# A change to a kernel

A Trainium2 kernel in raw Bass. Each change is traced through the code before it is run; then its result is given, and at the end why.

## The inputs

From the reference program:

~~~python
kernel_name = 'mk_decoder_preln_d2_seqx_r4_e1f229'
~~~

The reference program's inputs, by name, type and shape:

~~~text
x: float32 [8, 512, 256]
ctx_1024: float32 [8, 64, 256]
mask_Bx1xSxS2_bk1: bool [8, 1, 512, 64]
L0_attn_w_q: float32 [256, 1024]
L0_attn_w_k: float32 [256, 1024]
L0_attn_w_v: float32 [256, 1024]
L0_attn_w_proj: float32 [1024, 256]
L0_attn_b_proj: float32 [256]
L0_attn_ln_gamma: float32 [256]
L0_attn_ln_beta: float32 [256]
L0_xattn_Wq: float32 [256, 256]
L0_xattn_bq: float32 [256]
L0_xattn_Wk: float32 [256, 256]
L0_xattn_bk: float32 [256]
L0_xattn_Wv: float32 [256, 256]
L0_xattn_bv: float32 [256]
L0_ffn_W1: float32 [8, 1024, 256]
L0_ffn_b1: float32 [8, 1024]
L0_ffn_W2: float32 [8, 256, 1024]
L0_ffn_b2: float32 [8, 256]
L1_attn_gate_norm_w: float32 [256]
L1_attn_gate_in_norm_w: float32 [256]
L1_attn_gate_w: float32 [8, 256]
L1_attn_gp_norm_w: float32 [8, 256]
L1_attn_gp_w: float32 [8, 1024, 256]
L1_attn_dp_norm_w: float32 [8, 512]
L1_attn_dp_w: float32 [8, 256, 512]
L1_xattn_Wq: float32 [256, 256]
L1_xattn_bq: float32 [256]
L1_xattn_Wk: float32 [256, 256]
L1_xattn_bk: float32 [256]
L1_xattn_Wv: float32 [256, 256]
L1_xattn_bv: float32 [256]
L1_xattn_Wo: float32 [256, 256]
L1_xattn_bo: float32 [256]
L1_ffn_w1: float32 [1024, 256]
L1_ffn_b1: float32 [1024]
L1_ffn_w2: float32 [256, 1024]
L1_ffn_b2: float32 [256]
~~~

## The kernel

This version passes the check below. Parts that the changes do not touch are left out, as marked.

~~~python
from contextlib import ExitStack
import numpy as np
import concourse.bass as bass
from concourse import mybir
F32 = mybir.dt.float32
F16 = mybir.dt.float16
BF16 = mybir.dt.bfloat16
I32 = mybir.dt.int32
U32 = mybir.dt.uint32
U8 = mybir.dt.uint8
ALU = mybir.AluOpType
ACT = mybir.ActivationFunctionType
AX = mybir.AxisListType
# ... lines 14 to 16 left out
P = 128
B, S, D = 8, 512, 256
TT = S // P
NT = B * TT
DC = D // P
SK = 64
ROUND = 1.5 * 2.0 ** 23
RSQRT_SEED = float(0x5F3759DF)
# ... lines 25 to 27 left out
        self.X = self.sb("X", [P, NT + TT, D], F32)
        self.ident = self.sb("ident", [P, P], F32)
        self.ident16 = self.sb("ident16", [P, P], BF16)
        self.ones_row = self.sb("ones_row", [1, P], F32)
        self.row_stats, self.mean_var = self.sb("row_stats", [P, NT, 6], F32), self.sb("mean_var", [P, NT, 2], F32)
        self.ps = ctx.enter_context(nc.psum_tensor("ps", [P, 8, 512], F32))
    def sb(self, name, shape, dt, ctx=None):
        return (ctx or self.ctx).enter_context(self.nc.sbuf_tensor(name, shape, dt))
    def sem(self, name, ctx=None):
        return (ctx or self.ctx).enter_context(self.nc.semaphore(name))
# ... lines 38 to 42 left out
    def __init__(self, core, ctx, tag, eps, tiles=TT):
        self.core, self.eps = core, eps
# ... lines 45 to 47 left out
        self.half = core.sb(f"{tag}_half", [P, tiles], F32, ctx)
        self.rstd = core.sb(f"{tag}_rstd", [P, tiles], F32, ctx)
        self.tmp = core.sb(f"{tag}_tmp", [P, tiles], F32, ctx)
# ... lines 51 to 67 left out
def rsqrt(nc, dve, out, value, half, tmp, steps=range(3)):
    if 0 in steps:
        nc.vector.tensor_scalar(tmp.bitcast(I32), value.bitcast(I32), 1, None, ALU.arith_shift_right)
        nc.vector.tensor_scalar(half, value, -0.5, None, ALU.mult)
        dve.drain()
        nc.vector.tensor_scalar(out.bitcast(I32), tmp.bitcast(I32), -1.0, RSQRT_SEED, ALU.mult, ALU.add)
        dve.drain()
    for _ in steps:
        nc.vector.tensor_tensor(tmp, out, out, ALU.mult)
        dve.drain()
        nc.vector.tensor_tensor(tmp, tmp, half, ALU.mult)
        dve.drain()
        nc.vector.scalar_tensor_tensor(out=out, in0=tmp, scalar=1.5, in1=out, op0=ALU.add, op1=ALU.mult)
        dve.drain()
# ... lines 82 to 91 left out
        self.core, self.n = core, n
        self.most = core.sb(f"{tag}_most", [n, 1], F32, ctx)
        self.row = core.sb(f"{tag}_row", [n, P], F32, ctx)
        self.all, self.columns = core.ps[:, back, 0:n], core.ps[0:n, there, 0:P]
        self.ready, self.turned, self.spread, self.done = (
            core.sem(f"{tag}_{what}", ctx) for what in ("ready", "turned", "spread", "done"))
    def turn(self, pe, column):
        nc, ident = self.core.nc, self.core.ident
# ... lines 100 to 103 left out
        nc, ident = self.core.nc, self.core.ident
# ... lines 105 to 123 left out
        made = core.sem("constants_made")
# ... lines 125 to 141 left out
def self_attention(core, x, w_q, w_k, w_v, w_proj, b_proj, gamma, beta):
    nc, X, ps, ident = core.nc, core.X, core.ps, core.ident
# ... lines 144 to 152 left out
    with ExitStack() as ctx:
        sb = lambda name, shape, dt=F32: core.sb(f"a_{name}", shape, dt, ctx)
        sem = lambda name: core.sem(f"a_{name}", ctx)
        lasting = lambda name: core.sem(f"a_{name}")
        wq, wk, wv = (sb(n, [P, 2, DC, HH], F16) for n in ("wq", "wk", "wv"))
        wp = sb("wp", [P, HC, D])
        bias, gam, bet = (sb(n, [P, D]) for n in ("bias", "gam", "bet"))
        peak, peak_all = sb("peak", [P, 3]), sb("peak_all", [P, 3])
        power, up, down = sb("power", [P, 3], I32), sb("up", [P, 3], I32), sb("down", [P, 3], I32)
# ... lines 162 to 207 left out
        ROW, ST, AV, JOB = 0, 2, 5, 6
# ... lines 209 to 271 left out
                def turn_rows(c, bank):
                    take(bank)
                    for t in range(TT):
                        last = nc.tensor.transpose(ps[:, JOB + bank, t * P:(t + 1) * P], xn[:, t, c * P:(c + 1) * P], ident[:])
                    last.then_inc(job_act, 1)
# ... lines 277 to 308 left out
                def rows(c, pair):
                    s = c % 2
                    if pair == 0:
                        pe.wait_ge(qd_loaded[s], 16 * 2)
                        pe.sem_inc(qd_loaded[s], -(16 * 2))
                    pe.wait_ge(row_taken, 1)
                    pe.sem_inc(row_taken, -1)
                    for j in (2 * pair, 2 * pair + 1):
                        last = nc.tensor.matmul(ps[:, ROW + j % 2, :], qd[:, s, j, :], qk[:, s, K_HI, :], start=True, stop=True)
                    last.then_inc(row_full, 1)
# ... lines 319 to 815 left out
        self.core, self.bank = core, bank
# ... lines 817 to 822 left out
    def rows(self, dve, b):
        ln, X = self.ln, self.core.X
        ln.statistics(dve, lambda t: X[:, b * TT + t, :])
        ln.inverse_root(dve)
        self.normalise(dve, b)
# ... lines 828 to 842 left out
        nc, ps, bank = self.core.nc, self.core.ps, self.bank if bank is None else bank
# ... lines 844 to 855 left out
class GateRows:
    E, K = 8, 2
    SEQUENCES = (3, B - 3)
    TILES = tuple(TT * n for n in SEQUENCES)
    ROOM_T = max(TILES)
    def __init__(self, core, routes, ctx):
        self.core, self.slot, self.share = core, routes.slot, routes.share
        sb = lambda name, shape, dt=F32: core.sb(f"gate_{name}", shape, dt, ctx)
        sem = lambda name: core.sem(f"gate_{name}", ctx)
        E, K, T = self.E, self.K, self.ROOM_T
        self.ROOM = min(int(512 * 1.5), NT * P // E)
        self.ROWS = E * self.ROOM
        assert K == routes.K and self.ROWS == routes.ROWS
        self.outbox = routes.outbox
        self.inbox = core.nc.dram_tensor("expert_in", (self.ROWS, D), F32, kind="Internal").ap()
        self.u = sb("u", [P, NT, D])
        self.logits = sb("logits", [P, NT, E])
        self.probs, self.hot, self.before = (sb(n, [P, T, E]) for n in ("probs", "hot", "before"))
# ... lines 874 to 881 left out
        self.made, self.less_top, self.powers = sem("made"), sem("less_top"), sem("powers")
# ... lines 883 to 887 left out
        first = sum(self.TILES[:h])
# ... lines 889 to 951 left out
        nc, ps, N = self.core.nc, self.core.ps, self.TILES[h] * self.E
# ... lines 953 to 956 left out
        nc, ps, E, n = self.core.nc, self.core.ps, self.E, self.TILES[h]
        N = n * E
        place, before, hot, sums = (x[:, 0:n] for x in (self.place, self.before, self.hot, self.sums))
# ... lines 960 to 970 left out
        last = nc.vector.tensor_tensor(place, before, upto_count, ALU.add)
# ... lines 972 to 994 left out
        tiles = self.tiles(h)
# ... lines 996 to 1000 left out
def middle(core, gate, context, w_q, b_q, w_k, b_k, w_v, b_v, w_1, b_1, w_2, b_2, gate_norm, gate_in_norm, gate_w):
    nc, X, ps, ident, ident16 = core.nc, core.X, core.ps, core.ident, core.ident16
# ... lines 1003 to 1005 left out
    FC = F // P
    BANKS, EARLY = 8, 6
    E = gate.E
# ... lines 1009 to 1011 left out
    CHOICE = [sum(gate.SEQUENCES[:h + 1]) - 1 + GATES for h in range(EARLY_PARTS)]
    ps16 = lambda i: ps[:, i, :].bitcast(BF16)
    with ExitStack() as ctx:
        sb = lambda name, shape, dt=F32: core.sb(f"c_{name}", shape, dt, ctx)
        sbf = lambda name, shape, dt=F32: core.sb(f"f_{name}", shape, dt, ctx)
        sem = lambda name: core.sem(f"c_{name}", ctx)
        lasting = lambda name: core.sem(f"c_{name}")
# ... lines 1019 to 1022 left out
        peak, step, per_step = (sb(n, [P, 3]) for n in ("peak", "step", "per_step"))
# ... lines 1024 to 1041 left out
        bias = sbf("bias", [P, 2, DC])
# ... lines 1043 to 1045 left out
        square, root_half, root_tmp, root = (sbg(n, [P, 4, TT]) for n in ("square", "root_half", "root_tmp", "root"))
# ... lines 1047 to 1059 left out
        up, minus_up = sbg("up", [P, 1]), sbg("minus_up", [P, 1])
# ... lines 1061 to 1063 left out
        v_ready, squared, per_made, u_made, zeros_made = (semg(n) for n in ("v_ready", "squared", "per_made", "u_made", "zeros_made"))
        r_made, r_turned, r_out, gates_full = (semg(n) for n in ("r_made", "r_turned", "r_out", "gates_full"))
# ... lines 1066 to 1112 left out
        with nc.Block() as block:
# ... lines 1114 to 1169 left out
                def turn_rows(src, bank, done):
                    for t in range(TT):
                        last = nc.tensor.transpose(ps[:, bank, t * P:(t + 1) * P], src(t), ident[:])
                    last.then_inc(done, 1)
                def rows(b, c, bank):
                    if c == 0:
                        pe.wait_ge(rows_made, 1)
                        pe.sem_inc(rows_made, -1)
                    take(bank)
                    turn_rows(lambda t: xn[:, t, c * P:(c + 1) * P], bank, rows_turned)
# ... lines 1180 to 1430 left out
                def rows_turned_out(c, bank):
                    act.wait_ge(rows_turned, 1)
                    act.sem_inc(rows_turned, -1)
                    nc.scalar.activation(xnT[:, c, :], ps[:, bank, :], ACT.Copy).then_inc(free[bank], 1)
                    act.drain().then_inc(rows_out, 1)
# ... lines 1436 to 1586 left out
            def _(dve):
# ... lines 1588 to 1590 left out
                def less_maximum(bank):
                    dve.wait_ge(sc_full, 1)
                    dve.sem_inc(sc_full, -1)
                    rows = ps[:, bank, 0:TT * SK].rearrange("p (t k) -> p t k", k=SK)
# ... lines 1595 to 1599 left out
                def seed(value, half, tmp, root):
# ... lines 1601 to 1718 left out
                dve.drain().then_inc(over.ready, 1)
                dve.wait_ge(gate_loaded, 16 * 3)
                nc.vector.tensor_reduce(gw_sum[0:E, :], gw[:], AX.X, ALU.add, apply_absolute_value=True).then_inc(gw_part, 1)
# ... lines 1722 to 1793 left out
class Routes:
    def __init__(self, core, ctx):
        self.core = core
        self.K = 2
        self.ROWS = NT * P
        self.outbox = core.nc.dram_tensor("expert_out", (self.ROWS + 1, D), F32, kind="Internal").ap()
# ... lines 1800 to 1806 left out
    def choose(self, pool, b, first=False):
# ... lines 1808 to 1819 left out
    def add(self, dve, b, choices=range(2)):
# ... lines 1821 to 1832 left out
def experts(core, routes, gate, up_norm, up_w, down_norm, down_w):
    nc, X, ps, ident, ident16 = core.nc, core.X, core.ps, core.ident, core.ident16
    E, I, K = 8, 512, 2
    ROOM = min(int(I * 1.5), NT * P // E)
    ROWS = E * ROOM
    assert ROOM == gate.ROOM
    inbox, outbox = gate.inbox, gate.outbox
    RT = ROOM // P
    assert RT == TT
    O = 2 * I
    OC, IC = O // P, I // P
    ps16 = lambda i: ps[:, i, :].bitcast(BF16)
    with ExitStack() as outer:
        upT = core.sb("m_upT", [P, E, DC, O], BF16, outer)
        downT = core.sb("m_downT", [P, E, IC, D], BF16, outer)
        w_mean = core.sb("m_w_mean", [P, E, 2], F32, outer)
# ... lines 1849 to 1852 left out
        def load(sp, e, j):
            sp.dma_start(x_in[:, j], inbox[e * ROOM:(e + 1) * ROOM, :].rearrange("(t p) d -> p t d", p=P)).then_inc(x_loaded[j], 16)
        with ExitStack() as ctx:
            sb = lambda name, shape, dt=F32: core.sb(f"g_{name}", shape, dt, ctx)
            sem = lambda name: core.sem(f"g_{name}", ctx)
            lasting = lambda name: core.sem(f"g_{name}")
            junk = sb("junk", [P, OC * D], BF16)
            BUFFERS = 3
            W_UP, W_ALL = OC * D, OC * D + DC * I
            stage = [sb(f"stage{j}", [P, W_ALL]) for j in range(BUFFERS)]
            up = [w[:, 0:W_UP].rearrange("p (c h) -> p c h", h=D) for w in stage]
# ... lines 1864 to 1871 left out
            with nc.Block() as block:
                @block.sync
                def _(sp):
                    for e in range(E):
# ... lines 1876 to 1879 left out
                        sp.dma_start(up[j], up_w[e].rearrange("(c p) h -> p c h", p=P)).then_inc(w_loaded[j], 16)
# ... lines 1881 to 1888 left out
                def _(pool):
# ... lines 1890 to 1893 left out
                def _(act):
                    gate.power(act, REST)
                    def magnitudes(e):
# ... lines 1897 to 1899 left out
                        for i, w in enumerate((up[j], down[j])):
                            flat = w.rearrange("p c n -> p (c n)")
                            nc.scalar.activation(junk[:, 0:flat.shape[1]], flat, ACT.Abs, accum_out=w_sum[:, j, i:i + 1])
                            act.drain()
                        act.drain().then_inc(w_part, 1)
                    def turned_out(e):
                        for i in range(3):
# ... lines 1907 to 1909 left out
                            nc.scalar.activation(dst, ps16(TURNED + i), ACT.Copy).then_inc(w_out, 1)
# ... lines 1911 to 1917 left out
                def _(pe):
# ... lines 1919 to 1922 left out
                    def turn(e):
# ... lines 1924 to 1928 left out
                        for m in range(DC):
                            for c in range(OC):
                                last = nc.tensor.transpose(ps16(TURNED + m)[:, c * P:(c + 1) * P],
                                                           w3[:, c * D + m * P:c * D + (m + 1) * P], ident16[:])
                            last.then_inc(w_turned, 1)
                        for c in range(IC):
                            for m in range(DC):
                                at = OC * D + m * I + c * P
                                last = nc.tensor.transpose(ps16(TURNED + DC)[:, c * D + m * P:c * D + (m + 1) * P], w3[:, at:at + P], ident16[:])
# ... lines 1938 to 1951 left out
                def _(dve):
# ... lines 1953 to 1956 left out
                    for e in range(E):
# ... lines 1958 to 1960 left out
                        mean = w_mean[:, e, :]
                        for i, n in enumerate((O * D, D * I)):
# ... lines 1963 to 1967 left out
                        parts = ((0, up[j], slice(0, W_UP)), (1, down[j], slice(W_UP, W_ALL)))
                        flat = lambda w: w.rearrange("p c n -> p (c n)")
                        for i, w, part in parts:
                            nc.vector.tensor_scalar(below[:, part], flat(w), minus_half_w[:, i:i + 1], None, ALU.is_lt)
                        dve.drain()
                        if e:
                            dve.wait_ge(w3_used, 1)
                            dve.sem_inc(w3_used, -1)
                        for i, w, part in parts:
                            nc.vector.scalar_tensor_tensor(out=w3[:, part], in0=flat(w), scalar=half_w[:, i:i + 1], in1=below[:, part],
                                                           op0=ALU.is_gt, op1=ALU.subtract)
                        dve.drain().then_inc(w_round, 1)
                        dve.drain().then_inc(w_used, 1)
                    dve.wait_ge(w3_used, 1)
                    dve.sem_inc(w3_used, -1)
        with ExitStack() as ctx:
# ... lines 1984 to 2029 stand in the diff
                def _(pool):
                    def weigh_rows(e):
                        pool.wait_ge(x_loaded[e % 2], 16)
                        pool.sem_inc(x_loaded[e % 2], -16)
# ... lines 2034 to 2157 stand in the diff
                        pe.sem_inc(r2_out, -2)
                        for t in range(RT):
                            for c in range(IC):
                                last = nc.tensor.matmul(ps[:, R2T + t // 2, (t % 2) * D:(t % 2 + 1) * D], r2T[:, t, c, :], downT[:, e, c, :],
# ... lines 2162 to 2195 stand in the diff
                        dve.drain()
                        nc.vector.tensor_scalar(peak[:], peak[:], 1e-5, None, ALU.max)
                        dve.drain()
                        nc.vector.reciprocal(per_row[:, j], peak[:])
# ... lines 2200 to 2261 stand in the diff
    HD = D // H
    HPC = P // HD
    KEYS = B * SK
    CT = KEYS // P
    PC = H * SK // P
    with ExitStack() as ctx:
        sb = lambda name, shape, dt=F32: core.sb(f"x_{name}", shape, dt, ctx)
        sem = lambda name: core.sem(f"x_{name}", ctx)
        lasting = lambda name: core.sem(f"x_{name}")
        ahead = LookAhead(core, ctx, "x", 7)
# ... lines 2272 to 2288 left out
        kv_loaded, loaded, made = lasting("kv_loaded"), lasting("loaded"), sem("made")
# ... lines 2290 to 2298 left out
        SC, PT, AV, OT, OUT, MISC = 0, 2, 4, 5, 6, 7
        CHUNK = (MISC, OUT)
        KV_LOADS, LOADS = 1 + 2 + DC + 1, 2 + DC + 2
        with nc.Block() as block:
            @block.sync
            def _(sp):
                def load_w(i, done):
                    sp.dma_start(w[:, i], (w_q, w_k, w_v, w_o)[i].rearrange("(c p) n -> p c n", p=P)).then_inc(done, 16)
                def load_column(dst, src, done):
                    for c in range(DC):
                        sp.dma_start(dst[:, c:c + 1], src[c * P:(c + 1) * P].unsqueeze(1)).then_inc(done, 16)
# ... lines 2310 to 2319 left out
                next_weights.load(sp)
# ... lines 2321 to 2323 left out
            def _(pool):
# ... lines 2325 to 2334 left out
                pool.drain().then_inc(made, 2)
                for b in range(2):
                    routes.choose(pool, b, first=(b == 0))
                    routes.fetch(pool, range(2))
                def add_bias(b):
                    pool.wait_ge(rows_kept, 1)
                    pool.sem_inc(rows_kept, -1)
                    seq = X[:, bass.ds(b * TT, TT), :]
# ... lines 2343 to 2367 left out
            def _(pe):
# ... lines 2369 to 2484 left out
            def _(act):
                act.wait_ge(kv_loaded, 16 * KV_LOADS)
                for c in range(DC):
                    act.wait_ge(pre_full, 1)
                    act.sem_inc(pre_full, -1)
                    nc.scalar.activation(cT[:, c, :], ps[:, c, :], ACT.Copy).then_inc(pre_out, 1)
                for m in range(DC):
                    act.wait_ge(pre_full, 1)
                    act.sem_inc(pre_full, -1)
                    nc.scalar.activation(kT[:, m, :], ps[:, m, :], ACT.Identity, bias=bk_col[:, m:m + 1]).then_inc(pre_out, 1)
                def queries_out(m):
                    act.wait_ge(q_full, 1)
                    act.sem_inc(q_full, -1)
                    nc.scalar.activation(qT[:, m, :], ps[:, CHUNK[m], :], ACT.Identity, bias=bq_col[:, m:m + 1]).then_inc(q_out, 1)
# ... lines 2499 to 2503 left out
                def outputs_out():
                    act.wait_ge(oT_full, 1)
                    act.sem_inc(oT_full, -1)
                    nc.scalar.activation(oT[:].rearrange("p c q -> p (c q)"), ps[:, OT, 0:D], ACT.Copy).then_inc(oT_out, 1)
                def normalise(b):
                    act.wait_ge(root_made, 1)
                    act.sem_inc(root_made, -1)
                    for t in range(TT):
                        nc.scalar.activation(ahead.xn[:, t, :], X[:, b * TT + t, :], ACT.Identity,
                                             scale=ahead.ln.rstd[:, t:t + 1], bias=shift[:, t:t + 1])
# ... lines 2514 to 2516 left out
                def sequence(b, more, first=False):
                    for t in range(TT):
                        act.wait_ge(pT_full, 1)
                        act.sem_inc(pT_full, -1)
                        nc.scalar.activation(pT[:].rearrange("p c q -> p (c q)"),
                                             ps[:, PT:PT + 2, :].rearrange("p b n -> p (b n)"), ACT.Copy).then_inc(pT_out, 1)
# ... lines 2523 to 2535 left out
                act.wait_ge(made, 1)
                act.sem_inc(made, -1)
# ... lines 2538 to 2556 left out
            def _(dve):
# ... lines 2558 to 2579 left out
                def root(steps):
# ... lines 2581 to 2656 left out
class PairWeights:
    F = 1024
    FC = F // P
# ... lines 2660 to 2664 left out
        self.core = core
# ... lines 2666 to 2670 left out
        self.up, self.minus_up = core.sb("q_up", [P, 1], F32, ctx), core.sb("q_minus_up", [P, 1], F32, ctx)
        self.per_made = core.sem("q_per_made", ctx)
        self.parts = ((self.w1, self.unit1, self.per1, self.w1_8, self.FC), (self.w2, self.unit2, self.per2, self.w2_8, DC))
    def load(self, sp):
        w_1, b_1, w_2, b_2 = self.src
        sp.dma_start(self.w1[:], w_1.rearrange("(c p) h -> p c h", p=P)).then_inc(self.loaded, 16)
        sp.dma_start(self.w2[:], w_2.rearrange("(c p) o -> p c o", p=P)).then_inc(self.loaded, 16)
        sp.dma_start(self.b1_rows[:], b_1.rearrange("(c p) -> c p", p=P)).then_inc(self.loaded, 16)
        sp.dma_start(self.b2_rows[:], b_2.rearrange("(c p) -> c p", p=P)).then_inc(self.loaded, 16)
        sp.wait_ge(self.loaded, 16 * self.LOADS)
# ... lines 2681 to 2693 left out
    def whole(self, act, i):
        nc = self.core.nc
        w, unit, per, w8, n = self.parts[i]
        act.wait_ge(self.per_made, 1)
        act.sem_inc(self.per_made, -1)
        for c in range(n):
            nc.scalar.activation(w[:, c, :], w[:, c, :], ACT.Identity, scale=per[:, c:c + 1], bias=self.up[:])
        act.drain()
        nc.scalar.activation(w8[:].rearrange("p c n -> p (c n)"), w[:].rearrange("p c n -> p (c n)"), ACT.Identity,
                             bias=self.minus_up[:])
        act.drain()
def quantised_pair(core, weights, result):
    nc, X, ps, ident, ident16 = core.nc, core.X, core.ps, core.ident, core.ident16
    F, FC = weights.F, weights.FC
    EPS = weights.EPS
    ps16 = lambda i: ps[:, i, :].bitcast(BF16)
    b1_rows, b2_rows = weights.b1_rows, weights.b2_rows
    w1_8, w2_8, up, minus_up = weights.w1_8, weights.w2_8, weights.up, weights.minus_up
    unit1, per1, unit2, per2 = weights.unit1, weights.per1, weights.unit2, weights.per2
    loaded, LOADS = weights.loaded, weights.LOADS
    with ExitStack() as ctx:
        sb = lambda name, shape, dt=F32: core.sb(f"q_{name}", shape, dt, ctx)
        sem = lambda name: core.sem(f"q_{name}", ctx)
        mean_var = core.mean_var
        value, half, newton, rstd, row_shift = (sb(n, [P, NT]) for n in ("value", "half", "newton", "rstd", "row_shift"))
# ... lines 2719 to 2724 left out
        h_peaks, h_peak = sb("h_peaks", [P, B, FC]), sb("h_peak", [P, FC])
        h_most, h_unit, h_per = sb("h_most", [P, 1]), sb("h_unit", [P, 1]), sb("h_per", [P, 1])
        hb, scale, shift = sb("hb", [P, FC]), sb("scale", [P, FC]), sb("shift", [P, FC])
# ... lines 2728 to 2742 left out
        ROWS, TURN, OUT, BACK = 4, 2, 4, 6
# ... lines 2744 to 2755 left out
                def turn_rows(b):
                    j = b % 2
                    pe.wait_ge(rows_dve, 1)
                    pe.sem_inc(rows_dve, -1)
                    pe.wait_ge(rows_act, 1)
                    pe.sem_inc(rows_act, -1)
                    for c in range(DC):
                        pe.wait_ge(turned_out, 1)
                        pe.sem_inc(turned_out, -1)
                        for t in range(TT):
                            last = nc.tensor.transpose(ps[:, ROWS + 2 * j + c, t * P:(t + 1) * P], xn[:, j, t, c * P:(c + 1) * P], ident[:])
                        last.then_inc(turned, 1)
                    if b + 2 < B:
                        pe.drain().then_inc(rows_used_dve, 1)
# ... lines 2770 to 2783 left out
                def hidden(b, c, bank):
                    for m in range(DC):
                        last = nc.tensor.matmul(ps[:, bank, :], w1T[:, m, c * P:(c + 1) * P], x8[:, m, b * S:(b + 1) * S],
                                                start=(m == 0), stop=(m == DC - 1))
                    return last
# ... lines 2789 to 2920 left out
                def hidden_out(c):
                    act.wait_ge(h_full, 1)
                    act.sem_inc(h_full, -1)
                    nc.scalar.activation(z[:, c % 4, :], ps[:, c % 4, :], ACT.Relu, scale=scale[:, c:c + 1],
                                         bias=shift[:, c:c + 1]).then_inc(z_made, 1)
# ... lines 2926 to 3024 left out
                def round_hidden(b, c):
                    dve.wait_ge(z_made, 1)
                    dve.sem_inc(z_made, -1)
                    nc.vector.tensor_scalar(h8[:, b % 2, c, :], z[:, c % 4, :], ROUND, -ROUND, ALU.add, ALU.add).then_inc(z_used, 1)
                    if c == FC - 1:
                        dve.drain().then_inc(h8_made, 1)
# ... lines 3031 to 3055 left out
        core = Core(nc, ctx)
# ... lines 3057 to 3077 left out
    for name, value in inputs.items():
# ... lines 3079 to 3085 left out
~~~

## The check

Each version is built for the chip and then run in the instruction-level simulator with its race detector on. The run must end, and the outputs must be finite and agree with the reference within bounds. A version can fail by a data race, a semaphore race, a deadlock, NaN or inf, wrong values, a read of memory that it has not written, or a refusal by the build. The simulator fills memory that was never written with NaN and refuses most reads of bytes that still belong to an earlier tile.

## Change 1, to the kernel above

~~~diff
--- before.py
+++ after.py
@@ -1984,46 +1984,52 @@
             sb = lambda name, shape, dt=F32: core.sb(f"e_{name}", shape, dt, ctx)
             sem = lambda name: core.sem(f"e_{name}", ctx)
             lasting = lambda name: core.sem(f"e_{name}")
+            ABOVE = 1536.0
+            ps_f16 = lambda i: ps[:, i, :].bitcast(F16)
+            ident_f16, above, minus_above = sb("ident_f16", [P, P], F16), sb("above", [P, 1]), sb("minus_above", [P, 1])
             down_n = sb("down_n", [P, E, I])
             junk = sb("junk", [P, 2 * I], BF16)
-            value, half, tmp, rstd, peak, per_step = (sb(n, [P, RT]) for n in ("value", "half", "tmp", "rstd", "peak", "per_step"))
-            h_peak = sb("h_peak", [P, RT])
-            h_squares, step, h_step = sb("h_squares", [P, RT]), sb("step", [P, 2, RT]), sb("h_step", [P, 2, RT])
-            minus_round = sb("minus_round", [P, 1])
-            per_row = sb("per_row", [P, 2, RT])
-            a, r, rT = sb("a", [P, 2, RT, D]), sb("r", [P, RT, D], BF16), sb("rT", [P, RT, DC, P], BF16)
+            value, seed, tmp = (sb(n, [P, RT]) for n in ("value", "seed", "tmp"))
+            half = sb("half", [P, 2, RT])
+            peak, per_row, step = sb("peak", [P, RT]), sb("per_row", [P, 2, RT]), sb("step", [P, 2, RT])
+            h_peak, h_squares, rstd, h_most = (sb(n, [P, 2, RT]) for n in ("h_peak", "h_squares", "rstd", "h_most"))
+            per_step, h_step = sb("per_step", [P, 2, RT]), sb("h_step", [P, 2, RT])
+            a, r, rT = sb("a", [P, 2, RT, D]), sb("r", [P, RT, D], F16), sb("rT", [P, 2, RT, DC, P], BF16)
             gated, h = sb("gated", [P, 2, I]), sb("h", [P, RT, I])
             weighed = gate.u[:, 0:4 * RT, :].rearrange("p (j t a) d -> p j t (a d)", j=2, a=2)
-            r2, r2T = sb("r2", [P, RT, I], BF16), sb("r2T", [P, RT, IC, P], BF16)
+            r2, r2T = sb("r2", [P, RT, I], F16), sb("r2T", [P, RT, IC, P], BF16)
             c_out = sb("c_out", [P, RT, D])
-            x_used = sem("x_used")
-            rows_weighed, per_made, h_ready = (sem(n) for n in ("rows_weighed", "per_made", "h_ready"))
-            h_squared, h_squared_all = sem("h_squared"), sem("h_squared_all")
-            a_round, h_round, made = sem("a_round"), sem("h_round"), sem("made")
-            r_made, r_turned, r_out = sem("r_made"), sem("r_turned"), sem("r_out")
-            g_full, y_full, gated_made, h_made = (sem(n) for n in ("g_full", "y_full", "gated_made", "h_made"))
-            r2_made, r2_turned, r2_out = sem("r2_made"), sem("r2_turned"), sem("r2_out")
+            made, ident_made, x_used = sem("made"), sem("ident_made"), sem("x_used")
+            rows_weighed, per_made, r_made, r_out = (sem(n) for n in ("rows_weighed", "per_made", "r_made", "r_out"))
+            g_full, y_full, gated_made = (sem(n) for n in ("g_full", "y_full", "gated_made"))
+            h_squared_all, seeded, h_most_made, h_step_made = (
+                sem(n) for n in ("h_squared_all", "seeded", "h_most_made", "h_step_made"))
+            per_step_made, r2_dve, r2_act = sem("per_step_made"), sem("r2_dve"), sem("r2_act")
+            r2_out = sem("r2_out")
             c_full, c_made, c_stored = (sem(n) for n in ("c_full", "c_made", "c_stored"))
+            h_made, r_turned, r2_turned = lasting("h_made"), lasting("r_turned"), lasting("r2_turned")
             R2T, RIN, G = 0, 3, 4
+            ACT_TILES = (2, 3)
+            DVE_TILES = (0, 1)
             with nc.Block() as block:
                 @block.sync
                 def _(sp):
+                    def load_next(e):
+                        sp.wait_ge(x_used, 1)
+                        sp.sem_inc(x_used, -1)
+                        if e + 2 < E:
+                            load(sp, e + 2, e % 2)
                     def store(e):
                         sp.wait_ge(c_made, RT)
                         sp.sem_inc(c_made, -RT)
-                        sp.dma_start(outbox[bass.ds(e * ROOM, ROOM), :].rearrange("(t p) d -> p t d", p=P), c_out[:]).then_inc(c_stored, 16)
+                        sp.dma_start(outbox[e * ROOM:(e + 1) * ROOM, :].rearrange("(t p) d -> p t d", p=P), c_out[:]).then_inc(c_stored, 16)
                     sp.dma_start(down_n[:], row_of(down_norm)).then_inc(down_loaded, 16)
+                    for e in range(3):
+                        load_next(e)
                     for e in range(E):
-                        if e + 2 < E:
-                            sp.wait_ge(x_used, 1)
-                            sp.sem_inc(x_used, -1)
-                            load(sp, e + 2, e % 2)
-                        if e >= 2:
-                            store(e - 2)
-                    for e in range(E - 2, E):
+                        if e + 3 < E:
+                            load_next(e + 3)
                         store(e)
-                    sp.wait_ge(x_used, 2)
-                    sp.sem_inc(x_used, -2)
                     sp.wait_ge(up_loaded, 16)
                     sp.wait_ge(down_loaded, 16)
                 @block.gpsimd
@@ -2034,124 +2040,150 @@
                         nc.gpsimd.tensor_tensor(a[:, e % 2], x_in[:, e % 2], up_n[:, e, :].unsqueeze(1).broadcast_to([P, RT, D]), ALU.mult)
                         pool.drain().then_inc(x_used, 1)
                         pool.drain().then_inc(rows_weighed, 1)
-                    def scale_rows(e):
+                    def round_rows(e):
                         pool.wait_ge(per_made, 1)
                         pool.sem_inc(per_made, -1)
+                        if e:
+                            pool.wait_ge(r_turned, e)
                         for t in range(RT):
-                            nc.gpsimd.tensor_scalar(a[:, e % 2, t, :], a[:, e % 2, t, :], per_row[:, e % 2, t:t + 1], ROUND, ALU.mult, ALU.add)
-                        pool.drain().then_inc(a_round, 1)
+                            nc.gpsimd.tensor_scalar(r[:, t, :], a[:, e % 2, t, :], per_row[:, e % 2, t:t + 1], ABOVE, ALU.mult, ALU.add)
+                        pool.drain().then_inc(r_made, 1)
+                    def roots(e):
+                        j = e % 2
+                        root, most = rstd[:, j], h_most[:, j]
+                        pool.wait_ge(seeded, 1)
+                        pool.sem_inc(seeded, -1)
+                        for _ in range(3):
+                            nc.gpsimd.tensor_tensor(tmp[:], root, root, ALU.mult)
+                            pool.drain()
+                            nc.gpsimd.tensor_tensor(tmp[:], tmp[:], half[:, j], ALU.mult)
+                            pool.drain()
+                            nc.gpsimd.tensor_scalar(tmp[:], tmp[:], 1.5, None, ALU.add)
+                            pool.drain()
+                            nc.gpsimd.tensor_tensor(root, tmp[:], root, ALU.mult)
+                            pool.drain()
+                        nc.gpsimd.tensor_tensor(most, h_peak[:, j], root, ALU.mult)
+                        pool.drain()
+                        nc.gpsimd.tensor_scalar(most, most, 1e-5, None, ALU.max)
+                        pool.drain().then_inc(h_most_made, 1)
+                        nc.gpsimd.tensor_scalar(h_step[:, j], most, 1.0 / 127.0, None, ALU.mult)
+                        pool.drain()
+                        nc.gpsimd.tensor_scalar(h_step[:, j], h_step[:, j], w_mean[:, e, 1:2], None, ALU.mult)
+                        pool.drain().then_inc(h_step_made, 1)
                     pool.wait_ge(up_loaded, 16)
                     weigh_rows(0)
                     weigh_rows(1)
-                    scale_rows(0)
-                    for e in range(1, E):
-                        scale_rows(e)
-                        if e + 1 < E:
-                            pool.wait_ge(h_ready, 1)
-                            pool.sem_inc(h_ready, -1)
-                            weigh_rows(e + 1)
+                    round_rows(0)
+                    weigh_rows(2)
+                    round_rows(1)
+                    for e in range(E):
+                        if e + 2 < E:
+                            round_rows(e + 2)
+                        roots(e)
+                        if e + 3 < E:
+                            weigh_rows(e + 3)
                 @block.scalar
                 def _(act):
-                    def whole(out, rows, ready, done):
-                        act.wait_ge(ready, 1)
-                        act.sem_inc(ready, -1)
-                        nc.scalar.activation(out.rearrange("p t n -> p (t n)"), rows.rearrange("p t n -> p (t n)"), ACT.Identity,
-                                             bias=minus_round[:]).then_inc(done, 1)
-                    def rows_turned_out():
-                        act.wait_ge(r_turned, 1)
-                        act.sem_inc(r_turned, -1)
-                        nc.scalar.activation(rT[:].rearrange("p t c q -> p (t c q)"), ps16(RIN), ACT.Copy).then_inc(r_out, 1)
-                    def gate(j, t):
+                    def rows_turned_out(e):
+                        act.wait_ge(r_turned, e + 1)
+                        nc.scalar.activation(rT[:, e % 2].rearrange("p t c q -> p (t c q)"), ps_f16(RIN), ACT.Identity,
+                                             bias=minus_above[:]).then_inc(r_out, 1)
+                    def gate(e, t):
                         act.wait_ge(g_full, 1)
                         act.sem_inc(g_full, -1)
                         nc.scalar.activation(gated[:, t % 2, :], ps[:, G + 2 * (t % 2), :], ACT.Silu,
-                                             scale=step[:, j, t:t + 1]).then_inc(gated_made, 1)
-                    def square_hidden(t):
-                        act.wait_ge(h_made, 1)
-                        act.sem_inc(h_made, -1)
+                                             scale=step[:, e % 2, t:t + 1]).then_inc(gated_made, 1)
+                    def square_hidden(e, t):
+                        act.wait_ge(h_made, e * RT + t + 1)
                         nc.scalar.activation(junk[:, (t % 2) * I:(t % 2 + 1) * I], h[:, t, :], ACT.Square,
-                                             accum_out=h_squares[:, t:t + 1]).then_inc(h_squared, 1)
-                    def hidden_out():
-                        for i in range(2):
-                            act.wait_ge(r2_turned, 1)
-                            act.sem_inc(r2_turned, -1)
-                            nc.scalar.activation(r2T[:, 2 * i:2 * i + 2].rearrange("p t c q -> p (t c q)"), ps16(R2T + i),
-                                                 ACT.Copy).then_inc(r2_out, 1)
-                    def results(j):
-                        act.wait_ge(c_stored, 16)
-                        act.sem_inc(c_stored, -16)
+                                             accum_out=h_squares[:, e % 2, t:t + 1])
+                    def round_hidden(e):
+                        act.wait_ge(per_step_made, 1)
+                        act.sem_inc(per_step_made, -1)
+                        for t in ACT_TILES:
+                            last = nc.scalar.activation(r2[:, t, :], weighed[:, e % 2, t, :], ACT.Identity,
+                                                        scale=per_step[:, e % 2, t:t + 1], bias=above[:])
+                        last.then_inc(r2_act, 1)
+                    def hidden_out(e, i):
+                        act.wait_ge(r2_turned, 2 * e + i + 1)
+                        nc.scalar.activation(r2T[:, 2 * i:2 * i + 2].rearrange("p t c q -> p (t c q)"), ps_f16(R2T + i),
+                                             ACT.Identity, bias=minus_above[:]).then_inc(r2_out, 1)
+                    def results(e):
+                        act.wait_ge(h_step_made, 1)
+                        act.sem_inc(h_step_made, -1)
+                        if e:
+                            act.wait_ge(c_stored, 16)
+                            act.sem_inc(c_stored, -16)
                         for i in range(2):
                             act.wait_ge(c_full, 1)
                             act.sem_inc(c_full, -1)
                             for t in (2 * i, 2 * i + 1):
                                 nc.scalar.activation(c_out[:, t, :], ps[:, R2T + i, (t % 2) * D:(t % 2 + 1) * D], ACT.Copy,
-                                                     scale=h_step[:, j, t:t + 1]).then_inc(c_made, 1)
-                    def expert(j, last, first=False):
-                        if not first:
-                            whole(r2[:], weighed[:, (j + 1) % 2], h_round, r2_made)
-                        square_hidden(0)
-                        square_hidden(1)
-                        if not first:
-                            hidden_out()
-                        for t in (2, 3):
-                            gate(j, t)
-                            square_hidden(t)
-                        act.drain().then_inc(h_squared_all, 1)
-                        if not last:
-                            whole(r[:], a[:, (j + 1) % 2], a_round, r_made)
-                        if not first:
-                            results((j + 1) % 2)
-                        if not last:
-                            rows_turned_out()
-                            gate((j + 1) % 2, 0)
-                            gate((j + 1) % 2, 1)
-                    act.sem_inc(c_stored, 16)
+                                                     scale=h_step[:, e % 2, t:t + 1]).then_inc(c_made, 1)
                     act.wait_ge(made, 1)
                     act.sem_inc(made, -1)
-                    whole(r[:], a[:, 0], a_round, r_made)
-                    rows_turned_out()
+                    rows_turned_out(0)
                     gate(0, 0)
                     gate(0, 1)
-                    expert(0, last=False, first=True)
-                    with act.Fori(0, E // 2 - 2) as pair:
-                        expert(1, last=False)
-                        expert(0, last=False)
-                    expert(1, last=False)
-                    expert(0, last=False)
-                    expert(1, last=True)
-                    whole(r2[:], weighed[:, 1], h_round, r2_made)
-                    hidden_out()
-                    results(1)
+                    for e in range(E):
+                        square_hidden(e, 0)
+                        square_hidden(e, 1)
+                        gate(e, 2)
+                        gate(e, 3)
+                        if e + 1 < E:
+                            rows_turned_out(e + 1)
+                        square_hidden(e, 2)
+                        square_hidden(e, 3)
+                        act.drain().then_inc(h_squared_all, 1)
+                        if e:
+                            round_hidden(e - 1)
+                        if e + 1 < E:
+                            gate(e + 1, 0)
+                        if e:
+                            hidden_out(e - 1, 0)
+                            hidden_out(e - 1, 1)
+                        if e + 1 < E:
+                            gate(e + 1, 1)
+                        if e:
+                            results(e - 1)
+                    round_hidden(E - 1)
+                    hidden_out(E - 1, 0)
+                    hidden_out(E - 1, 1)
+                    results(E - 1)
                     act.wait_ge(c_stored, 16)
                     act.sem_inc(c_stored, -16)
                 @block.tensor
                 def _(pe):
-                    def turn_rows():
+                    def turn_rows(e):
                         pe.wait_ge(r_made, 1)
                         pe.sem_inc(r_made, -1)
                         for t in range(RT):
                             for c in range(DC):
                                 at = (t * DC + c) * P
-                                last = nc.tensor.transpose(ps16(RIN)[:, at:at + P], r[:, t, c * P:(c + 1) * P], ident16[:])
+                                last = nc.tensor.transpose(ps_f16(RIN)[:, at:at + P], r[:, t, c * P:(c + 1) * P], ident_f16[:])
                         last.then_inc(r_turned, 1)
-                        pe.wait_ge(r_out, 1)
-                        pe.sem_inc(r_out, -1)
                     def up(e, t):
-                        pe.wait_ge(h_squared, 1)
-                        pe.sem_inc(h_squared, -1)
+                        if t == 0:
+                            pe.wait_ge(r_out, 1)
+                            pe.sem_inc(r_out, -1)
+                        n = e * RT + t
+                        if n >= 2:
+                            pe.wait_ge(h_made, n - 1)
                         for half_no, full in ((0, g_full), (1, y_full)):
                             for c in range(DC):
-                                last = nc.tensor.matmul(ps[:, G + 2 * (t % 2) + half_no, :], rT[:, t, c, :],
+                                last = nc.tensor.matmul(ps[:, G + 2 * (t % 2) + half_no, :], rT[:, e % 2, t, c, :],
                                                         upT[:, e, c, half_no * I:(half_no + 1) * I], start=(c == 0), stop=(c == DC - 1))
                             last.then_inc(full, 1)
                     def turn_hidden():
-                        pe.wait_ge(r2_made, 1)
-                        pe.sem_inc(r2_made, -1)
+                        pe.wait_ge(r2_dve, 1)
+                        pe.sem_inc(r2_dve, -1)
+                        pe.wait_ge(r2_act, 1)
+                        pe.sem_inc(r2_act, -1)
                         for i in range(2):
                             for t in (2 * i, 2 * i + 1):
                                 for c in range(IC):
                                     at = ((t % 2) * IC + c) * P
-                                    last = nc.tensor.transpose(ps16(R2T + i)[:, at:at + P], r2[:, t, c * P:(c + 1) * P], ident16[:])
+                                    last = nc.tensor.transpose(ps_f16(R2T + i)[:, at:at + P], r2[:, t, c * P:(c + 1) * P], ident_f16[:])
                             last.then_inc(r2_turned, 1)
                     def down(e):
                         pe.wait_ge(r2_out, 2)
@@ -2162,34 +2194,29 @@
                                                         start=(c == 0), stop=(c == IC - 1))
                             if t % 2:
                                 last.then_inc(c_full, 1)
-                    def expert(e, last, first=False):
-                        if not first:
-                            turn_hidden()
+                    pe.wait_ge(ident_made, 1)
+                    pe.sem_inc(ident_made, -1)
+                    turn_rows(0)
+                    up(0, 0)
+                    up(0, 1)
+                    for e in range(E):
                         up(e, 2)
                         up(e, 3)
-                        if not first:
+                        if e + 1 < E:
+                            turn_rows(e + 1)
+                            up(e + 1, 0)
+                        if e:
+                            turn_hidden()
+                        if e + 1 < E:
+                            up(e + 1, 1)
+                        if e:
                             down(e - 1)
-                        if not last:
-                            turn_rows()
-                            up(e + 1, 0)
-                            up(e + 1, 1)
-                    pe.sem_inc(h_squared, 2)
-                    turn_rows()
-                    up(0, 0)
-                    up(0, 1)
-                    expert(0, last=False, first=True)
-                    with pe.Fori(0, E - 2) as e:
-                        expert(e + 1, last=False)
-                    expert(E - 1, last=True)
                     turn_hidden()
                     down(E - 1)
-                    pe.wait_ge(h_squared, 2)
-                    pe.sem_inc(h_squared, -2)
                 @block.vector
                 def _(dve):
-                    def mean_of(e, i):
-                        return w_mean[:, bass.ds(e, 1), i]
-                    def rows(e, j):
+                    def rows(e):
+                        j = e % 2
                         dve.wait_ge(rows_weighed, 1)
                         dve.sem_inc(rows_weighed, -1)
                         nc.vector.tensor_reduce(peak[:], a[:, j], AX.X, ALU.max, apply_absolute_value=True)
@@ -2200,62 +2227,66 @@
                         nc.vector.tensor_scalar(step[:, j], peak[:], 1.0 / 127.0, None, ALU.mult)
                         dve.drain()
                         nc.vector.tensor_scalar(per_row[:, j], per_row[:, j], 127.0, None, ALU.mult)
-                        nc.vector.tensor_scalar(step[:, j], step[:, j], mean_of(e, 0), None, ALU.mult)
+                        nc.vector.tensor_scalar(step[:, j], step[:, j], w_mean[:, e, 0:1], None, ALU.mult)
                         dve.drain().then_inc(per_made, 1)
-                    def hidden(j, t):
+                    def hidden(e, t):
                         dve.wait_ge(gated_made, 1)
                         dve.sem_inc(gated_made, -1)
                         dve.wait_ge(y_full, 1)
                         dve.sem_inc(y_full, -1)
-                        nc.vector.scalar_tensor_tensor(out=h[:, t, :], in0=ps[:, G + 1 + 2 * (t % 2), :], scalar=step[:, j, t:t + 1],
+                        nc.vector.scalar_tensor_tensor(out=h[:, t, :], in0=ps[:, G + 1 + 2 * (t % 2), :], scalar=step[:, e % 2, t:t + 1],
                                                        in1=gated[:, t % 2, :], op0=ALU.mult, op1=ALU.mult).then_inc(h_made, 1)
-                    def weigh(e, j, tiles):
+                    def weigh(e, tiles):
+                        j = e % 2
                         dve.drain()
                         for t in tiles:
                             nc.vector.tensor_tensor(weighed[:, j, t, :], h[:, t, :], down_n[:, e, :], ALU.mult)
                         dve.drain()
                         part = slice(tiles[0], tiles[-1] + 1)
-                        nc.vector.tensor_reduce(h_peak[:, part], weighed[:, j, part], AX.X, ALU.max, apply_absolute_value=True)
-                    def hidden_rows(e, j):
+                        nc.vector.tensor_reduce(h_peak[:, j, part], weighed[:, j, part], AX.X, ALU.max, apply_absolute_value=True)
+                    def first_root(e):
+                        j = e % 2
                         dve.wait_ge(h_squared_all, 1)
                         dve.sem_inc(h_squared_all, -1)
-                        nc.vector.tensor_scalar(value[:], h_squares[:], 1.0 / I, 1e-8, ALU.mult, ALU.add)
+                        nc.vector.tensor_scalar(value[:], h_squares[:, j], 1.0 / I, 1e-8, ALU.mult, ALU.add)
                         dve.drain()
-                        rsqrt(nc, dve, rstd[:], value[:], half[:], tmp[:])
-                        nc.vector.tensor_tensor(h_peak[:], h_peak[:], rstd[:], ALU.mult)
+                        nc.vector.tensor_scalar(seed[:].bitcast(I32), value[:].bitcast(I32), 1, None, ALU.arith_shift_right)
+                        nc.vector.tensor_scalar(half[:, j], value[:], -0.5, None, ALU.mult)
                         dve.drain()
-                        nc.vector.tensor_scalar(h_peak[:], h_peak[:], 1e-5, None, ALU.max)
+                        nc.vector.tensor_scalar(rstd[:, j].bitcast(I32), seed[:].bitcast(I32), -1.0, RSQRT_SEED, ALU.mult, ALU.add)
+                        dve.drain().then_inc(seeded, 1)
+                    def round_hidden(e):
+                        j = e % 2
+                        dve.wait_ge(h_most_made, 1)
+                        dve.sem_inc(h_most_made, -1)
+                        nc.vector.reciprocal(per_step[:, j], h_most[:, j])
                         dve.drain()
-                        nc.vector.reciprocal(per_step[:], h_peak[:])
-                        nc.vector.tensor_scalar(h_step[:, j], h_peak[:], 1.0 / 127.0, None, ALU.mult)
-                        dve.drain()
-                        nc.vector.scalar_tensor_tensor(out=per_step[:], in0=per_step[:], scalar=127.0, in1=rstd[:], op0=ALU.mult, op1=ALU.mult)
-                        nc.vector.tensor_scalar(h_step[:, j], h_step[:, j], mean_of(e, 1), None, ALU.mult)
-                        dve.drain()
-                        for t in range(RT):
-                            nc.vector.tensor_scalar(weighed[:, j, t, :], weighed[:, j, t, :], per_step[:, t:t + 1], ROUND, ALU.mult, ALU.add)
-                        dve.drain().then_inc(h_round, 1)
-                    def expert(e, j, last):
-                        hidden(j, 0)
-                        hidden(j, 1)
-                        dve.drain().then_inc(h_ready, 1)
-                        weigh(e, j, (0, 1))
-                        if not last:
-                            rows(e + 1, (j + 1) % 2)
-                        hidden(j, 2)
-                        weigh(e, j, (2,))
-                        hidden(j, 3)
-                        weigh(e, j, (3,))
-                        hidden_rows(e, j)
-                    nc.vector.memset(minus_round[:], -ROUND).then_inc(made, 1)
-                    rows(0, 0)
+                        nc.vector.scalar_tensor_tensor(out=per_step[:, j], in0=per_step[:, j], scalar=127.0, in1=rstd[:, j], op0=ALU.mult, op1=ALU.mult)
+                        dve.drain().then_inc(per_step_made, 1)
+                        if e:
+                            dve.wait_ge(r2_turned, 2 * e)
+                        for t in DVE_TILES:
+                            last = nc.vector.tensor_scalar(r2[:, t, :], weighed[:, j, t, :], per_step[:, j, t:t + 1], ABOVE, ALU.mult, ALU.add)
+                        last.then_inc(r2_dve, 1)
+                    nc.vector.memset(above[:], ABOVE)
+                    nc.vector.memset(minus_above[:], -ABOVE).then_inc(made, 1)
+                    nc.vector.tensor_copy(ident_f16[:], ident[:]).then_inc(ident_made, 1)
+                    rows(0)
+                    rows(1)
                     dve.wait_ge(down_loaded, 16)
-                    with dve.Fori(0, E // 2 - 1) as pair:
-                        for j in range(2):
-                            expert(pair * 2 + j, j, last=False)
-                    expert(E - 2, 0, last=False)
-                    expert(E - 1, 1, last=True)
-                    dve.sem_inc(h_ready, -2)
+                    for e in range(E):
+                        hidden(e, 0)
+                        hidden(e, 1)
+                        weigh(e, (0, 1))
+                        hidden(e, 2)
+                        hidden(e, 3)
+                        if e:
+                            round_hidden(e - 1)
+                        if e + 2 < E:
+                            rows(e + 2)
+                        weigh(e, (2, 3))
+                        first_root(e)
+                    round_hidden(E - 1)
 def masked_attention(core, routes, next_weights, context, mask, w_q, b_q, w_k, b_k, w_v, b_v, w_o, b_o):
     nc, X, ps, ident = core.nc, core.X, core.ps, core.ident
     H = 16
~~~

### Trace

1. The diff in order.
 - Allocations: adds `ps_f16`, `ident_f16`, `above`, `minus_above`, `seed`. Doubles `half`, `h_peak`, `h_squares`, `rstd`, `per_step`, `rT`. `r` and `r2` become F16. `h_made`, `r_turned`, `r2_turned` become lasting and monotone.
 - sync: `load_next(e)` and `store(e)` reordered.
 - gpsimd: `round_rows` writes `r` in F16; `roots` runs Newton steps.
 - scalar: bias `minus_above` on evacuation, `round_hidden` for tiles 2, 3, unrolled order.
 - tensor: F16 transposes in banks RIN=3 and R2T=0,1; `up` on banks 4 to 7.
 - vector: `first_root`, `round_hidden` for tiles 0, 1, constants, `rows` two ahead.

2. Rounding. Is 1536 right for F16? In [1024, 2048) the F16 spacing is 1. Values lie in 1536±127, so the write rounds to an integer, and adding -1536 returns it exactly. The engines compute in FP32, so the rounding occurs once, on output. A transpose is exact with a 0/1 F16 identity, and its output dtype equals its input dtype. BF16 holds integers to 127 exactly. Values agree.

3. Bank size for `ps_f16`: 512 fp32 make 1024 F16. `at` reaches (3·2+1)·128+128 = 1024. For R2T, ((1)·4+3)·128+128 = 1024. Both fit, and each 128-column write is aligned and even, as the Trainium skill's PSUM page requires of 2-byte transposes.

4. Sync. `x_used` is one count per `weigh_rows`, 8 in all. `load_next(0..2)` takes three, then `load_next(3..7)` for e=0..4: 8 taken. Loads 2..7 happen at e<6. `weigh_rows(0)` and (1) use the two earlier loads from the unseen preamble. `load_next(2)` needs `weigh_rows(2)`, which needs load 2 from `load_next(0)`: fine. `x_used` may rise above one before the take; is load e+2 then into the right slot? Each count comes in expert order, so decrementing once per count is sound. At e=0, `load_next(3)` precedes `store(0)`; `weigh_rows(3)` follows `roots(0)`, which waits for `seeded` 0. That does not depend on store 0. At e=1, `load_next(4)` waits for `weigh_rows(4)` after `roots(1)`; store(1) comes after. `roots(1)` needs `first_root(1)`, which needs scalar's `h_squared_all` of 1, reached before `results(0)`. No cycle with `c_stored` of 0: store(0) was issued after `load_next(3)`. results(1) waits for `c_stored` of store(0) in scalar's iteration 2, after `h_squared_all` 2. Fine.

5. Pool. Order: w0, w1, r0, w2, r1, then e: r(e+2), roots(e), w(e+3). Is `a[:,0]` overwritten by w2 while r0 reads it? Same queue, the cores keep to their partitions, and `pool.drain()` follows r0. Vector's `rows(0)` reads `a[:,0]` before `per_made`, which r0 takes. For w(3) into slot 1: r1 preceded it, and `rows(1)` preceded that. For e=0, r(2) needs `per_made` from `rows(2)` in vector iteration 0, and `r_turned >= 2`.

6. `per_row[:, j]` overwritten by `rows(2)`: was `round_rows(0)` done? `rows(2)` waits `rows_weighed` of w2, after r0. For `rows(e+2)`, w(e+2) follows round_rows(e) on the pool. `step[:, j]` is overwritten by rows(2) while scalar `gate(0, 2..3)` and vector `hidden(0, ...)` read it. `rows(2)` follows `hidden(0,3)`, which waited for `gated_made` from gate(0,3). Closed. `gate(1,·)` needs rows(1), early: `step[:,1]` visibility to scalar runs `per_made`, `r_made`, `r_turned`. Closed.

7. `per_made` and `rows_weighed` can each exceed one: rows(0), rows(1) both increment while pool decrements one. Counting waits with decrement by the single waiter are the scheme of these two semaphores. `rows_weighed` can reach 2 after w0 and w1; vector's first wait for 1 is met by w0 alone in pool order. The increments come from one ordered queue.

8. Scalar iteration 0 against PE. PE: turn_rows(0), up(0,0), up(0,1), up(0,2), up(0,3), turn_rows(1), up(1,0), up(1,1). up(0,2) waits `h_made` 1; up(0,3) 2; up(1,0), n=4, waits 3; up(1,1) waits 4. Scalar: gate(0,0), gate(0,1), squares after h_made 1, 2, gate(0,2), gate(0,3), rows_turned_out(1), squares 2, 3, drain, gate(1,0), gate(1,1). `gated[:, t%2]` is rewritten by gate(0,2): is h(0,0) done? g_full of up(0,2) followed `h_made` 1. Closed. PSUM banks 4 and 5 at up(0,2): gate(0,0) read bank 4, and h_made 1 implies gated_made. Closed.

9. Bank 3: turn_rows(e+1) overwrites it; has scalar read the previous one? `up(e,0)` took `r_out` before. Closed. `rT` slot e%2: rows_turned_out(2) writes slot 0 in iteration 1, up(0,·) finished as turn_rows follows up on the PE queue. `r` rewritten by round_rows(2) waits `r_turned` 2. Closed.

10. `h` reuse: hidden(1,0) writes h[0] while scalar squares h(0,0)? gate(1,0) is behind squares 0..3 of expert 0 and a drain; hidden waits its `gated_made`. hidden(1,2) likewise. Vector's weigh(0,·) reads of h precede on the same queue with drains. `junk` halves: squares t and t+2 write the same half on ACT; the later square waits for `h_made` from `hidden(e, t + 2)`, which waited for `gated_made` of a gate issued after the earlier square.

11. `weighed[:, j]`: weigh(2,(0,1)) writes slot 0. Who reads slot 0? Scalar round_hidden(0) in iteration 1, and vector's own. Vector's hidden(2,0) waited for gate(2,0), in scalar iteration 1 after round_hidden(0). ACT is FIFO and completion of gate follows it. Closed. `per_step[:, 0]` rewritten by round_hidden(2) likewise.

12. `h_peak`, `rstd`, `half`, two slots: first_root(2) writes slot 0 after vector round_hidden(1) in iteration 2, which waited `h_most_made` of roots(1), hence after roots(0). `h_step[:,0]` rewritten by roots(2): results(0) ran in scalar iteration 1; seeded 2 follows `h_squared_all` 2. Closed. `seed` is single and vector-only; `tmp` is pool-only. `h_squares[:,0]` for expert 2 written in iteration 2: first_root(0) read it; square(2,0) waits h_made 9, from vector after first_root(0). Closed.

13. Vector iteration e=1: round_hidden(0) waits h_most_made 0; roots(0) follows round_rows(2), which needs `per_made` of rows(2), vector iteration 0, and `r_turned` 2, from PE's turn_rows(1), which precedes turn_hidden. rows(2) needs w2, early. Iteration 1: rows(3) needs w3, after roots(0). Good. In iteration 6, round_hidden(5) needs roots(5), after round_rows(7): rows(7) was in iteration 5. Good.

14. round_hidden(e) waits `r2_turned >= 2e` on vector; scalar writes r2 tiles 2, 3 without it. Scalar's hidden_out(e-1,1) earlier waited r2_turned 2e. Closed. Does vector iteration 2 round_hidden(1) wait on r2_turned 2? PE turn_hidden(0) follows up(2,0), which waits h_made 7, from hidden(1,2), already issued in iteration 1. r2_act 0 is in scalar iteration 1. No cycle.

15. R2T banks: turn_hidden(1) overwrites banks 0, 1 after results(0) read them? PE: turn_hidden(1) waits r2_act(1), in scalar iteration 2 after results(0). Closed. down(0) writes after r2_out 2. `r2T` rewritten by hidden_out(1) after c_full 0 was waited. Closed. `c_out` rewritten after `c_stored`; final count 8 stores, 7+1 takes.

16. Constants: `above` has no semaphore; scalar reads it in round_hidden after per_step_made, behind vector drains. `made` is on `minus_above`. `ident_made` covers `ident_f16`. Legality: pool writes F16 SBUF; pointer scalars `per_row`, `w_mean[:, e, 1:2]` are [P,1]. `tensor_scalar` with one operation on pool is plain. Space: r, r2 unchanged; rT adds 2048 bytes, ident_f16 256, and the small tiles under 300; the left-out totals prevent a sum.

17. Lasting names `r_turned`, `h_made`, `r2_turned` end at 8, 32, 16, never reset; a lasting semaphore enters the outer context, and names are prefixed `e_`, with no clash printed. Cross-section uses are unseen.

18. Forecast: every suspicion closes. The riskiest access is scalar's write of `r2` tiles 2, 3, closed by `act.wait_ge(r2_turned, 2 * e + i + 1)`. What remains open is space and the mixed immediate and pointer operands on the pool.

Verdict before the run: it passes the check (chance of passing: 77 in 100).

### Result

The version passed the check. It also gave the right result on a Trainium2 chip.

## Why change 1 passed

A near version failed with a data race:

~~~text
RaceCondition: Single-core race (core 0)
WRITE(e_r2) without proper synchronization with prior op READ(e_r2) which is PE instruction #10844, but this WRITE is only synchronized with PE instructions through #10843.
Prior Instruction I-27820 :  PE Matmult out=[dt.float16@ps_set:[[8192, 128], [1, 128]]] in=[dt.float16@e_ident_f16_set:[[128, 128], [1, 128]], dt.float16@e_r2_set:[[2048, 128], [1, 128]]] start_tensor_calc=True stop_tensor_calc=True is_transpose=True tile_size=(128, 128) tile_position=(0, 0) 
[cut]
~~~

From that version to this one (the hunks that bear on the fault; 2 others are left out):

~~~diff
--- before.py
+++ after.py
@@ -2006,7 +2006,7 @@
                 sem(n) for n in ("h_squared_all", "seeded", "h_most_made", "h_step_made"))
             per_step_made, r2_dve, r2_act = sem("per_step_made"), sem("r2_dve"), sem("r2_act")
-            r2_turned, r2_out = sem("r2_turned"), sem("r2_out")
+            r2_out = sem("r2_out")
             c_full, c_made, c_stored = (sem(n) for n in ("c_full", "c_made", "c_stored"))
-            h_made, r_turned = lasting("h_made"), lasting("r_turned")
+            h_made, r_turned, r2_turned = lasting("h_made"), lasting("r_turned"), lasting("r2_turned")
             R2T, RIN, G = 0, 3, 4
             ACT_TILES = (2, 3)
@@ -2105,7 +2105,6 @@
                                                         scale=per_step[:, e % 2, t:t + 1], bias=above[:])
                         last.then_inc(r2_act, 1)
-                    def hidden_out(i):
-                        act.wait_ge(r2_turned, 1)
-                        act.sem_inc(r2_turned, -1)
+                    def hidden_out(e, i):
+                        act.wait_ge(r2_turned, 2 * e + i + 1)
                         nc.scalar.activation(r2T[:, 2 * i:2 * i + 2].rearrange("p t c q -> p (t c q)"), ps_f16(R2T + i),
                                              ACT.Identity, bias=minus_above[:]).then_inc(r2_out, 1)
@@ -2265,4 +2264,6 @@
                         nc.vector.scalar_tensor_tensor(out=per_step[:, j], in0=per_step[:, j], scalar=127.0, in1=rstd[:, j], op0=ALU.mult, op1=ALU.mult)
                         dve.drain().then_inc(per_step_made, 1)
+                        if e:
+                            dve.wait_ge(r2_turned, 2 * e)
                         for t in DVE_TILES:
                             last = nc.vector.tensor_scalar(r2[:, t, :], weighed[:, j, t, :], per_step[:, j, t:t + 1], ABOVE, ALU.mult, ALU.add)
~~~

The access most easily broken is the vector engine's write of `r2` tiles 0 and 1 while TensorE may still transpose the previous expert's `r2`. The line that keeps it right is `dve.wait_ge(r2_turned, 2 * e)`.

For e = 1 to 6 another path also orders it. `hidden(e + 1, 1)` waits on `y_full` from `up(e + 1, 1)`, which stands behind `turn_hidden()` for e - 1, and the Trainium skill's TensorE page says matmuls complete in program order.

For e = 7 no `up(8, 1)` exists. `h_most_made` leads back only to `up(7, 3)`, just before `turn_hidden()` for expert 6.

The near version lacks the wait. Its message has a WRITE of `e_r2` ordered through #10843 but not #10844, a transpose reading `e_r2`. Likely #10843 is the last matmul of `up(7, 3)`, #10844 the first transpose for expert 6, and the writer vector tile 0; the message names neither writer nor expert.

There scalar consumed `r2_turned` with `act.sem_inc(r2_turned, -1)`. Now the count only rises, so both engines can wait on it: vector needs 14 at e = 7, and expert 6's two transpose groups bring it to 13 and 14. The rule, that overwriting needs the reader's completion, is shown by the message.

The trace in hindsight. The forecast was right. Step 14 decided it, by setting `r2_turned >= 2e` on vector, but it never ran e = 7, where that wait alone is needed.

Step 18 is false: "The riskiest access is scalar's write of `r2` tiles 2, 3". The near version already had scalar wait on `r2_turned`, in the consuming form; the unordered write was likely vector's tiles 0, 1.

Step 12 is false for `h_peak`: "first_root(2) writes slot 0". `weigh(2, (0, 1))` writes it, before `round_hidden(1)`; the earlier `round_hidden(0)` wait on `h_most_made` closes it.

The result settles step 16's and 18's doubts over space and Pool operands, and step 17's over names and unseen uses. Steps 4, 16 and 17 leaned on left-out lines.

To carry over. When two engines each refill part of a buffer that TensorE transposes, check that each writer waits for the previous transposes, and run the last trip separately. There the next trip's matmuls, which ordered the earlier writes, are missing.
